# A change to a kernel

A Trainium2 kernel in raw Bass. Each change is traced through the code before it is run; then its result is given, and at the end why.

## The inputs

From the reference program:

~~~python
kernel_name = 'mk_macaron_d1_jaxref_r4_aebc8a'
_drawn_inputs = setup_inputs
def setup_inputs(seed: int=0):
    np.random.seed(seed)
    _w = jnp.asarray
    def _L0_attn_setup():
        import jax, jax.numpy as jnp
        import numpy as np
        NUM_HEADS = 16
        LN_EPS = 1e-05
        FEAT_EPS = 0.0001
        key = jax.random.key(seed)
        ks = jax.random.split(key, 4)
        B, L, D = (2, 512, 256)
        scale = 0.02
        return {'x': jax.random.normal(ks[0], (B, L, D), dtype=jnp.float32), 'Wqkv': jax.random.normal(ks[1], (3 * D, D), dtype=jnp.float32) * scale, 'bqkv': jnp.zeros((3 * D,), dtype=jnp.float32), 'Wout': jax.random.normal(ks[2], (D, D), dtype=jnp.float32) * scale, 'bout': jnp.zeros((D,), dtype=jnp.float32), 'gamma': jnp.ones((D,), dtype=jnp.float32), 'beta': jnp.zeros((D,), dtype=jnp.float32)}
    _L0_attn_in = _L0_attn_setup()
    def _L0_ffn_setup():
        import jax, jax.numpy as jnp
        import numpy as np
        BLOCK = 16
        _GRID = jnp.array([0.0, 0.5, 1.0, 1.5, 2.0, 3.0, 4.0, 6.0], dtype=jnp.float32)
        _MID = jnp.array([0.25, 0.75, 1.25, 1.75, 2.5, 3.5, 5.0], dtype=jnp.float32)
        def fp4_quant_dequant(x):
            shape = x.shape
            xb = x.reshape(shape[:-1] + (shape[-1] // BLOCK, BLOCK))
            scale = jnp.max(jnp.abs(xb), axis=-1, keepdims=True) / 6.0
            scale = jnp.maximum(scale, jnp.float32(1e-12))
            xn = xb / scale
            idx = jnp.searchsorted(_MID, jnp.abs(xn))
            q = _GRID[idx] * jnp.sign(xn) * scale
            return q.reshape(shape)
        def fp4_linear(x, w):
            xq = fp4_quant_dequant(x)
            wq = fp4_quant_dequant(w)
            return jnp.einsum('bsk,nk->bsn', xq, wq)
        key = jax.random.key(seed)
        k1, k2, k3, k4 = jax.random.split(key, 4)
        H, I = (256, 704)
        x = jax.random.normal(k1, (4, 1024, H), dtype=jnp.float32)
        w_gate = jax.random.normal(k2, (I, H), dtype=jnp.float32) * 0.02
        w_up = jax.random.normal(k3, (I, H), dtype=jnp.float32) * 0.02
        w_down = jax.random.normal(k4, (H, I), dtype=jnp.float32) * 0.02
        return {'x': x, 'w_gate': w_gate, 'w_up': w_up, 'w_down': w_down}
    _L0_ffn_in = _L0_ffn_setup()
    _d = {'L0_attn_x': _L0_attn_in['x'], 'L0_attn_Wqkv': _L0_attn_in['Wqkv'], 'L0_attn_bqkv': _L0_attn_in['bqkv'], 'L0_attn_Wout': _L0_attn_in['Wout'], 'L0_attn_bout': _L0_attn_in['bout'], 'L0_attn_gamma': _L0_attn_in['gamma'], 'L0_attn_beta': _L0_attn_in['beta'], 'L0_ffn_w_gate': _L0_ffn_in['w_gate'], 'L0_ffn_w_up': _L0_ffn_in['w_up'], 'L0_ffn_w_down': _L0_ffn_in['w_down']}
    _x0 = _d['L0_attn_x']
    _d['L0_attn_x'] = jax.random.normal(jax.random.fold_in(jax.random.key(seed), 1), (16, 1024, 256), dtype=_x0.dtype)
    del _x0
    return _d
def setup_inputs(seed=0):
    import zlib
    import numpy as np
    out = dict(_drawn_inputs(seed))
    spreads = {'L0_attn_bqkv': (0.0, 0.1),
     'L0_attn_bout': (0.0, 0.1),
     'L0_attn_gamma': (1.0, 0.2),
     'L0_attn_beta': (0.0, 0.1)}
    factors = {'L0_ffn_w_gate': 3.281, 'L0_ffn_w_up': 3.259, 'L0_ffn_w_down': 3.286}
    for name, (base, spread) in spreads.items():
        noise = np.random.default_rng([zlib.crc32(name.encode()), seed]).standard_normal(out[name].shape)
        drawn = base * np.exp(spread * noise) if base else spread * noise
        out[name] = jnp.asarray(drawn.astype(out[name].dtype))
    for name, factor in factors.items():
        out[name] = (out[name] * factor).astype(out[name].dtype)
    return out
~~~

## The kernel

This version passes the check below. Parts that the changes do not touch are left out, as marked.

~~~python
from contextlib import ExitStack
from dataclasses import dataclass
from typing import Callable
import math
import concourse.bass as bass
from concourse import mybir
F32 = mybir.dt.float32
F16 = mybir.dt.float16
BF16 = mybir.dt.bfloat16
I16 = mybir.dt.int16
I32 = mybir.dt.int32
ALU = mybir.AluOpType
# ... lines 13 to 20 left out
BLK = 16
XB = D // BLK
HB = INNER // BLK
HEADS, E = 16, 16
LN_EPS = 1e-5
FEAT_EPS = 1e-4
MIN_SCALE = 1e-12
EXP_MASK = 0x7F800000
HALF_MIN = 2.0 ** -14
TO_CODE = 1.5 * 2.0 ** 32
RPOW2_BITS = float((2 * 127 + 14) << 23)
WS = 2.0 ** 13
HL = 2 * INNER
HLC = HL // P
HIC = -(-INNER // P)
GU_SLICES = [(0, 512), (512, 1024), (1024, 2 * INNER)]
def blocks(ap):
    return ap.rearrange("p (b k) -> p b k", k=BLK)
def over_block(ap, n):
    return ap.unsqueeze(2).to_broadcast([ap.shape[0], n, BLK])
def column(ap, t):
    return ap[:, bass.ds(t, 1)]
def valid(t, n):
    return not isinstance(t, int) or 0 <= t < n
TURN = 8
ATTN_TURN = 4
def in_order(eng, step, first, end):
    for i in range(first, end):
        step(eng, i, i % 2)
def in_turns(eng, step, first, end, turn):
    with eng.Fori(first, end - turn + 1, turn) as i:
        for k in range(turn):
            step(eng, i + k, (first + k) % 2)
FIRST, DEPTH = 12, 6
def stages(eng, N, ffn_0, attn, ffn_1, ffn_ahead=6):
    first, ahead = FIRST, 4
    def loop_end(n_ahead, begin, turn):
# ... lines 58 to 68 stand in the diff
        ffn_1(eng, k - 6, k % 2)
    in_order(eng, ffn_1, 1, first)
    in_turns(eng, ffn_1, first, loop_end(6, first, TURN), TURN)
    in_order(eng, ffn_1, loop_end(6, first, TURN), N + DEPTH)
def macaron(nc, x, wqkv, bqkv, wout, bout, gamma, beta, wg, wu, wd, out):
    B, L, _ = x.shape
    N = B * L // P
    CH = L // P
    x_t = x.rearrange("b (c p) d -> (b c) p d", p=P)
    out_t = out.rearrange("b (c p) d -> (b c) p d", p=P)
    with ExitStack() as whole:
        def sem(name):
            return whole.enter_context(nc.semaphore(name))
        def sbuf(name, shape, dt=F32, scope=whole):
            return scope.enter_context(nc.sbuf_tensor(name, shape, dt))
        x_sb = sbuf("x_sb", [P, N, D])
        wgu_hi = sbuf("wgu_hi", [P, DC, 2 * INNER], F16)
        wgu_lo = sbuf("wgu_lo", [P, DC, 2 * INNER], F16)
        wd_hi = sbuf("wd_hi", [P, HLC, D], F16)
        wd_lo = sbuf("wd_lo", [P, HIC, D], F16)
        unscale = sbuf("unscale", [P, 4])
        ident = sbuf("ident", [P, P])
        ident16 = sbuf("ident16", [P, P], F16)
        minus_half = sbuf("minus_half", [P, 2])
        eps = sbuf("eps", [P, 1])
        minus_one = sbuf("minus_one", [P, 1])
        offsets = sbuf("offsets", [P, 2])
        A = attention_constants(sbuf, N)
        area = (nc.sbuf_base + 31) // 32 * 32
        sbuf("stage_area", [P, (nc.sbuf_usable_end - nc.sbuf_base) // 4 - 16])
        def at(name, offset, shape, dt=F32):
            return nc.alloc_sbuf_tensor_at(name, shape, dt, offset=area + offset)
        x_loaded, stored = sem("x_loaded"), sem("stored")
        attn_added = sem("attn_added")
        ffn_sems = {n: sem("ffn_" + n) for n in FFN_SEMS}
        attn_sems = {n: sem("attn_" + n) for n in ATTN_SEMS}
        scratch = x_sb[:].rearrange("p n d -> p (n d)")
# ... lines 106 to 112 left out
        def _(sp):
            ffn_step = of_ffn_0.sync
            in_order(sp, ffn_step, -9, -8)
            of_ffn.load_gate_up(sp)
            in_order(sp, ffn_step, -8, -7)
            of_ffn.load_down(sp)
            in_order(sp, ffn_step, -7, -6)
            of_attn.load(sp)
            in_order(sp, ffn_step, -6, -5)
            of_attn.load_v(sp, 0, 4)
            in_order(sp, ffn_step, -5, -4)
            of_attn.load_v(sp, 4, 8)
            in_order(sp, ffn_step, -4, -3)
            of_attn.load_rows(sp)
            in_order(sp, ffn_step, -3, 1)
            in_order(sp, ffn_step, 1, 2)
            of_ffn.turn_hi(sp)
            of_ffn.turn_lo(sp)
            in_order(sp, ffn_step, 2, 8)
            for k in range(4):
                of_attn.turn(sp, k)
# ... lines 134 to 139 left out
        def _(dve):
# ... lines 141 to 144 left out
            in_order(dve, ffn_step, -6, -3)
# ... lines 146 to 149 left out
            in_order(dve, ffn_step, -3, -2)
# ... lines 151 to 153 left out
            in_order(dve, ffn_step, -2, -1)
            of_attn.tops(dve)
            in_order(dve, ffn_step, -1, 0)
# ... lines 157 to 161 left out
            in_order(dve, ffn_step, 0, 1)
            of_ffn.lower(dve, 2)
            in_order(dve, ffn_step, 1, 3)
# ... lines 165 to 169 left out
        def _(pool):
# ... lines 171 to 173 left out
            in_order(pool, ffn_step, -6, -4)
            of_ffn.quotients(pool, 0)
            of_ffn.quotients(pool, 1)
            in_order(pool, ffn_step, -4, -1)
            of_attn.centre(pool)
            in_order(pool, ffn_step, -1, 0)
            of_ffn.quotients(pool, 2)
            in_order(pool, ffn_step, 0, 2)
            of_attn.lower(pool)
            in_order(pool, ffn_step, 2, FIRST)
            stages(pool, N, ffn_step, of_attn_steps.gpsimd, of_ffn_1.gpsimd)
        @block.scalar
        def _(act):
            ffn_step = of_ffn_0.scalar
            of_attn.masks(act)
            in_order(act, ffn_step, -6, -4)
            of_ffn.rounds(act, 0)
            of_ffn.rounds(act, 1)
            in_order(act, ffn_step, -4, -2)
# ... lines 193 to 195 left out
            in_order(act, ffn_step, -2, 0)
            of_ffn.rounds(act, 2)
            in_order(act, ffn_step, 0, 1)
            of_attn.upper(act)
            of_ffn.upper(act, 2)
            in_order(act, ffn_step, 1, FIRST)
            stages(act, N, ffn_step, of_attn_steps.scalar, of_ffn_1.scalar)
        @block.tensor
        def _(pe):
# ... lines 205 to 208 left out
            in_order(pe, ffn_step, -6, 1)
# ... lines 210 to 212 left out
            in_order(pe, ffn_step, 1, 4)
            of_ffn.down_turned(pe)
            in_order(pe, ffn_step, 4, 5)
            in_order(pe, ffn_step, 5, FIRST)
# ... lines 217 to 249 left out
class AttentionWeights:
# ... lines 251 to 263 left out
    turn: Callable
    turned: Callable
def prepare_ffn(nc, sem, scratch, wg, wu, wd, wgu_hi, wgu_lo, wd_hi, wd_lo, unscale, ident, ident16, minus_half, eps, minus_one, offsets):
# ... lines 267 to 271 left out
    with ExitStack() as scope:
# ... lines 273 to 364 left out
        def values(dve, w):
            dve.wait_ge(odd_ready, w + 1)
            mark(nc.vector.tensor_scalar(q[w].bitcast(I16), odd[w].bitcast(I16), TO_CODE, TO_CODE, ALU.add, ALU.subtract))
# ... lines 368 to 449 left out
FFN_SEMS = ("added", "neg_mean", "var", "var_eps", "rstd", "shift", "xn", "x_scale_hi", "x_scale_lo", "x_split", "turn", "xT_even", "xT_odd",
            "gate_done", "up_done", "silu", "h", "h_scale_hi", "h_unscale", "h_scale_lo", "h_split", "hT_even", "hT_odd",
            "down_done", "h_top", "h_pow2", "h_rpow2", "amax", "scale", "inv", "y", "quarter", "odd", "q")
X_AHEAD = 4
W = INNER + D
def ffn_places(**first):
    places, at = {}, 45696
    for name, size in (("h_unscale", 512), ("neg_mean", 4), ("var", 4), ("rstd", 4), ("shift", 4), ("scale", 4 * (W // BLK)), ("h_scale_hi", 2 * HB), ("h_scale_lo", 4 * HB), ("h_top", 4), ("h_pow2", 4), ("h_rpow2", 4)):
# ... lines 458 to 463 left out
FFN_PLACES = (ffn_places(hT=(0, 2816), h_hl=(5632, 8448), q=(11264, 13184), hx=(15104, 18944), y=22784, quarter=26624, odd=28544, silu=30464, xT=(33280, 34304),
                         x_hl=(35328, 36352), squares=(37376, 37888), scaled_x=38400, x_scale_hi=(38912, 38944), x_scale_lo=(38976, 39040)),
              ffn_places(hT=(3712, 6528), h_hl=(9344, 12160), silu=14976, xT=(17792, 18816), x_hl=(19840, 20864), q=(21888, 23808), quarter=25728, odd=27648, y=29568,
                         hx=(38272, 33408), squares=(42112, 42624), scaled_x=43136, x_scale_hi=(43648, 43680), x_scale_lo=(43712, 43776)))
def ffn(nc, S, T, at, N, half, x_sb, x_t, out_t, wgu_hi, wgu_lo, wd_hi, wd_lo, unscale, minus_half, eps, minus_one, offsets,
        x_loaded, attn_added, stored):
    base, round_base = half * N, half * (N + X_AHEAD)
    with ExitStack() as scope:
# ... lines 472 to 480 left out
        rstd, shift = pair("rstd", [P, 1]), pair("shift", [P, 1])
# ... lines 482 to 495 left out
        xT = pair("xT", [P, 2 * DC, P], F16)
# ... lines 497 to 506 left out
        def ready(eng, name, t, k=1, per=1):
            eng.wait_ge(S[name], (t + base) * per + k)
        def freed(eng, name, t, bufs, per=1):
            before = t + base - bufs + 1
            if not (isinstance(before, int) and before <= 0):
                eng.wait_ge(S[name], before * per)
        def turned(eng, name, t, par):
            eng.wait_ge(S[name + ("_even", "_odd")[par]], (t + base - par) * 8 + 16)
        def turned_before(eng, name, t, par):
            if not (isinstance(t + base, int) and t + base < 2):
                turned(eng, name, t - 2, par)
        def round_ready(eng, name, r):
            eng.wait_ge(S[name], r + X_AHEAD + round_base + 1)
        def round_freed(eng, name, r, bufs):
            before = r + X_AHEAD + round_base - bufs + 1
            if not (isinstance(before, int) and before <= 0):
                eng.wait_ge(S[name], before)
# ... lines 524 to 529 left out
        def load(sp, t):
            if not (isinstance(t, int) and t == 0):
                sp.wait_ge(x_loaded, t * 16)
                sp.sem_inc(S["turn"], 1)
            sp.dma_start(x_sb[:, t, :], x_t[t]).then_inc(x_loaded, 16)
        def sync_step(sp, i, par):
            tx, th, tl, to = i + 2, i - 2, i + 9, i - 6
# ... lines 537 to 539 left out
            if valid(tx, N):
                ready(sp, "x_split", tx)
                sp.sem_inc(S["turn"], 1)
                freed(sp, "up_done", tx, 2)
                sp.sem_inc(S["turn"], 1)
                sp.dma_start_transpose(xT[par][:], x_hl[par][:]).then_inc(S["xT" + even_odd], 16)
            if valid(th, N):
                ready(sp, "h_split", th)
                sp.sem_inc(S["turn"], 1)
                freed(sp, "down_done", th, 2)
                sp.sem_inc(S["turn"], 1)
                sp.dma_start_transpose(hT[par][:], h_hl[par][:]).then_inc(S["hT" + even_odd], 16)
            if half == 1 and valid(to, N):
                ready(sp, "added", to)
                sp.sem_inc(S["turn"], 1)
                sp.dma_start(out_t[to], x_sb[:, to, :]).then_inc(stored, 16)
        def vector_step(dve, i, par):
            oth = 1 - par
            th, tx, ta = i, i + X_AHEAD, i - 4
# ... lines 559 to 563 left out
            if valid(tx - 1, N):
                ready(dve, "x_scale_hi", tx - 1)
                nc.vector.tensor_tensor(x_scale_lo[oth][:], scale[oth][:, HB:], x_scale_hi[oth][:], ALU.subtract).then_inc(S["x_scale_lo"], 1)
            if front:
                if valid(th, N):
                    ready(dve, "h", th)
                if valid(tx, N):
                    ready(dve, "xn", tx)
# ... lines 572 to 581 left out
            if valid(ta, N):
                ready(dve, "down_done", ta)
                ready(dve, "h_unscale", ta)
                nc.vector.scalar_tensor_tensor(x_sb[:, ta, :], ps_down[:, 0:D], column(h_unscale, ta), x_sb[:, ta, :], ALU.mult, ALU.add).then_inc(S["added"], 1)
# ... lines 586 to 588 left out
            if valid(tx, N):
                freed(dve, "x_split", tx, 2)
# ... lines 591 to 593 left out
            if back:
# ... lines 595 to 597 left out
                if valid(tx - 1, N):
                    freed(dve, "x_split", tx - 1, 2)
                nc.vector.tensor_scalar(q[oth][:, back].bitcast(I16), odd[:, back].bitcast(I16), TO_CODE, TO_CODE, ALU.add, ALU.subtract).then_inc(S["q"], 1)
# ... lines 601 to 608 left out
            if valid(th, N):
                ready(dve, "h_pow2", th)
                nc.vector.tensor_scalar(h_rpow2[par][:].bitcast(I32), h_pow2[par][:].bitcast(I32), -1.0, RPOW2_BITS, ALU.mult, ALU.add).then_inc(S["h_rpow2"], 1)
        def gpsimd_step(pool, i, par):
            th, tx, ts = i - 2, i + 2, i + 5
            oth = 1 - par
            if valid(ts, N):
                ready(pool, "var", ts)
                freed(pool, "xn", ts, 2)
                nc.gpsimd.tensor_tensor(rstd[oth][:], var[oth][:], eps[:], ALU.add).then_inc(S["var_eps"], 1)
            if valid(tx, N):
                round_ready(pool, "q", i - 2)
                ready(pool, "x_scale_lo", tx)
                turned_before(pool, "xT", tx, par)
                nc.gpsimd.tensor_tensor(blocks(x_hl[par][:, 0:D]), blocks(q[par][:, INNER:]), over_block(x_scale_hi[par][:], XB), ALU.mult)
            if valid(ts, N):
                ready(pool, "var_eps", ts)
                nc.gpsimd.tensor_tensor(rstd[oth][:], rstd[oth][:], minus_half[:, 0:1], ALU.pow).then_inc(S["rstd"], 1)
            if valid(tx, N):
                nc.gpsimd.tensor_tensor(blocks(x_hl[par][:, D:]), blocks(q[par][:, INNER:]), over_block(x_scale_lo[par][:], XB), ALU.mult).then_inc(S["x_split"], 1)
            if valid(ts, N):
                ready(pool, "rstd", ts)
                pool.sem_inc(S["turn"], 1)
                nc.gpsimd.tensor_scalar(shift[oth][:], neg_mean[oth][:], 16.0, rstd[oth][:], ALU.mult, ALU.mult).then_inc(S["shift"], 1)
            if valid(th, N):
                round_ready(pool, "q", i - 2)
                ready(pool, "h_scale_lo", th)
                turned_before(pool, "hT", th, par)
                nc.gpsimd.tensor_tensor(blocks(h_hl[par][:, 0:INNER]), blocks(q[par][:, 0:INNER]), over_block(h_scale_hi[par][:], HB), ALU.mult)
                nc.gpsimd.tensor_tensor(blocks(h_hl[par][:, INNER:]), blocks(q[par][:, 0:INNER]), over_block(h_scale_lo[par][:], HB), ALU.mult).then_inc(S["h_split"], 1)
        def scalar_step(act, i, par):
            oth = 1 - par
            tg, ts, tm, tn = i, i - 1, i + 6, i + 5
# ... lines 642 to 650 left out
            if valid(tm, N):
                if half == 1 and isinstance(tm, int) and tm == 0:
                    for even_odd in ("_even", "_odd"):
                        act.wait_ge(T["xT" + even_odd], N * 8)
                if half == 0:
                    act.wait_ge(x_loaded, (tm + 1) * 16)
                else:
                    act.wait_ge(attn_added, tm + 1)
                freed(act, "shift", tm, 2)
                nc.scalar.activation(scaled_x[:], x_sb[:, tm, :], ACT.Copy, scale=-1.0 / (16.0 * D), accum_out=neg_mean[par][:]).then_inc(S["neg_mean"], 1)
            if valid(tm, N):
                ready(act, "neg_mean", tm)
                freed(act, "var_eps", tm, 2)
            if valid(ts, N):
                ready(act, "h_rpow2", ts)
                freed(act, "h_split", ts, 2)
                nc.scalar.activation(h_scale_hi[oth][:], scale[oth][:, 0:HB], ACT.Copy, scale=h_rpow2[oth][:]).then_inc(S["h_scale_hi"], 1)
                nc.scalar.activation(column(h_unscale, ts), h_pow2[oth][:], ACT.Copy, scale=unscale[:, 2:3]).then_inc(S["h_unscale"], 1)
            if valid(tm, N):
                nc.scalar.activation(squares[par][:], x_sb[:, tm, :], ACT.Square, bias=neg_mean[par][:], scale=1.0 / 16.0, accum_out=var[par][:]).then_inc(S["var"], 1)
            if valid(tn, N):
                if half == 1 and isinstance(tn, int) and tn < 2:
                    act.wait_ge(T["v_done"], N)
                    act.wait_ge(T["k_odd"], N + tn - 1)
                ready(act, "shift", tn)
                round_freed(act, "y", i + 1, 2)
            if back:
                round_ready(act, "quarter", i - 1)
                round_freed(act, "q", i - 1, 1)
                if half == 1 and isinstance(i, int) and i == 1 - X_AHEAD:
                    act.wait_ge(T["num_done"], N)
                nc.scalar.activation(odd[:, back], quarter[:, back], ACT.Identity, bias=offsets[:, 1:2], scale=HALF_MIN / 4.0).then_inc(S["odd"], 1)
            if valid(tn, N):
                nc.scalar.activation(hx[oth][:, INNER:], x_sb[:, tn, :], ACT.Identity, bias=shift[oth][:], scale=rstd[oth][:]).then_inc(S["xn"], 1)
        def tensor_step(pe, i, par):
            tg, td = i, i - 4
            if valid(tg, N):
                if half == 1 and isinstance(tg, int) and tg == 0:
                    pe.wait_ge(T["kv_first"], N)
                    pe.wait_ge(T["o_ready"], N)
                turned(pe, "xT", tg, par)
# ... lines 692 to 694 left out
                for s, (a, b) in enumerate(GU_SLICES):
                    for n, (c, w, k) in enumerate(terms):
                        last = nc.tensor.matmul(ps_gu[par][:, a:b], xT[par][:, c, :], w[:, k, a:b], start=(n == 0), stop=(n == len(terms) - 1))
# ... lines 698 to 700 left out
            if valid(td, N):
                if half == 1 and isinstance(td, int) and td == 0:
                    pe.wait_ge(T["z_gamma"], N)
                turned(pe, "hT", td, par)
                freed(pe, "added", td, 1)
# ... lines 706 to 710 left out
ATTN_SEMS = ("sums", "stats", "var", "rstd", "shift", "xn", "x_hi", "x_split", "turn", "xT_even", "xT_odd", "qk_done", "relu", "exp", "feat", "k_even", "k_odd",
             "q_feat", "q_rows", "v_done", "v_nat", "v_own", "v_eo_even", "v_eo_odd", "kT_done", "k_nat", "scores_done", "masked", "kv_done", "kv_first", "kv_second",
             "mid", "before", "num_done", "den", "rden", "o_ready", "o_hi", "o_split", "oT_even", "oT_odd", "proj_done",
             "z_sums", "z_stats", "z_gamma", "x_beta", "consts", "w_turned")
PAIRS = P // (2 * E)
VW = E + 1
QT = 3 * DC
@dataclass
class Constants:
# ... lines 720 to 722 left out
    o_scale: object
# ... lines 724 to 737 left out
def attention_constants(sbuf, N):
    def sb(name, shape, dt=F32):
        return sbuf("attn_" + name, shape, dt)
    return Constants(sb("w_hi", [P, QT + DC, DC, P], F16), sb("w_lo", [P, QT + DC, DC, P], F16), sb("unscale", [P, 2]), sb("o_scale", [P, 3]), sb("one", [P, 1]),
# ... lines 742 to 744 left out
ATTN_PLACES = {"o": 8352, "oT": (1024, 2048), "o_hl": (9376, 4096), "mid": (5632, 6176), "before": (6720, 7264), "first": 7808, "second": 11264, "k_nat": 12352, "zg": 13376,
               "k_eo": (15104, 17152), "scores": 19200, "v_nat": (23296, 24384), "v_eo": (25472, 27648), "q_feat": (29824, 30848), "q_rows": (31872, 33920),
               "expo": (35968, 38016), "xT": (40064, 41088), "x_hl": (42112, 43136), "xn": 44160,
               "bn6": 45184, "z_bn6": 45216, "mv": (45248, 45280), "rstd": (45376, 45408), "shift": (45440, 45472),
               "den": 45568, "rden": 45632}
def attention(nc, S, at, N, x_sb, A, ident, minus_half, eps, F, attn_added, set_up):
    unscale, o_scale, one, rows, causal, diag, even, odd, of_pair, of_pair_eps, eps2, own, ones3, bout3, feat_eps, keep = (
        A.unscale, A.o_scale, A.one, A.rows, A.causal, A.diag, A.even, A.odd, A.of_pair, A.of_pair_eps, A.eps2, A.own, A.ones3, A.bout3, A.feat_eps, A.keep)
    with ExitStack() as scope:
# ... lines 754 to 758 left out
            return scope.enter_context(nc.psum_tensor("attn_" + name, shape, dt))
        bn6 = sb("bn6", [P, 6])
        mv = pair("mv", [P, 4])
        rstd = pair("rstd", [P, 2])
        shift = pair("shift", [P, 1])
        xn = sb("xn", [P, D])
        x_hl = pair("x_hl", [P, 2 * D], F16)
        xT = pair("xT", [P, 2 * DC, P], F16)
        expo = pair("expo", [P, 2 * DC, P])
        q_feat = pair("q_feat", [P, DC, P])
        q_rows = pair("q_rows", [P, DC, 2, P])
        k_eo = pair("k_eo", [P, DC, 2, 2, SUB])
        k_nat = sb("k_nat", [P, D])
        v_nat = pair("v_nat", [P, 2, HEADS // 2, VW])
        v_eo = pair("v_eo", [P, 2, 2, HEADS // 2, VW])
        scores = sb("scores", [P, 2, DC, 2, 2, SUB])
        first, second = sb("first", [P, DC, PAIRS, VW]), sb("second", [P, DC, PAIRS, VW])
        mid = pair("mid", [P, DC, PAIRS, VW])
        before = pair("before", [P, DC, PAIRS, VW])
        den, rden = sb("den", [P, HEADS]), sb("rden", [P, HEADS])
        o = sb("o", [P, D])
        o_hl = pair("o_hl", [P, 2 * D], F16)
        oT = pair("oT", [P, 2 * DC, P], F16)
        z_bn6 = sb("z_bn6", [P, 6])
        zg = sb("zg", [P, D])
        ps_qk = psum("ps_qk", [P, 2 * DC, P])
        ps_kT_first = psum("ps_kT_first", [P, 512])
        ps_sc = psum("ps_sc", [P, 2, DC, 2, 2, SUB])
        ps_v_second = psum("ps_v_second", [P, 512])
        ps_num = psum("ps_num", [P, 2, 512])
        ps_z = psum("ps_z", [P, 512])
        def ready(eng, name, t, k=1, per=1):
            eng.wait_ge(S[name], t * per + k)
        def freed(eng, name, t, bufs, per=1):
            before = t - bufs + 1
            if not (isinstance(before, int) and before <= 0):
# ... lines 795 to 800 stand in the diff
            return slice(u * SUB // 2, (u + 1) * SUB // 2)
        ps_kT, ps_v = ps_kT_first[:, 0:D], ps_v_second[:, 0:D]
        WIDE = DC * PAIRS * VW
        num = ps_num[:, :, 0:WIDE].rearrange("p g (h w) -> p g h w", w=VW)
        def half_state(s):
            return (ps_kT_first, ps_v_second)[s][:, D:D + WIDE]
        def by_head(ap):
            return ap.rearrange("p c k w -> p (c k) w")
        def own_head():
            return own[:].rearrange("p c k -> p (c k)").unsqueeze(2).to_broadcast([P, DC * PAIRS, VW])
        def placed(eng, t, par):
            eng.wait_ge(S[("v_eo_even", "v_eo_odd")[par]], (t - par) * 16 + 32)
        def turned(eng, name, t, par):
            eng.wait_ge(S[name + ("_even", "_odd")[par]], (t - par) * 8 + 16)
        def turned_before(eng, name, t, par):
            if not (isinstance(t, int) and t < 2):
                turned(eng, name, t - 2, par)
        def sync_step(sp, i, par):
            tx, tv, to, oth = i + 3, i + 1, i - 1, 1 - par
            even_odd = ("_even", "_odd")[oth]
            if valid(tv, N):
                ready(sp, "v_nat", tv)
                sp.sem_inc(S["turn"], 1)
                freed(sp, "num_done", tv, 2)
                sp.sem_inc(S["turn"], 1)
                for a in range(2):
                    sp.dma_start(v_eo[oth][half(a), 1 - a, a], v_nat[oth][half(1 - a), a]).then_inc(S["v_eo" + even_odd], 16)
# ... lines 828 to 841 stand in the diff
            ts, tf, tm, tz, ta = i + 4, i + 1, i - 1, i - 3, i - 4
# ... lines 843 to 857 stand in the diff
                nc.vector.tensor_tensor(scores[:].rearrange("p g c s j q -> p (g c s j) q"), ps_sc[:].rearrange("p g c s j q -> p (g c s j) q"),
                                        causal[:].unsqueeze(1).to_broadcast([P, 4 * PAIRS, SUB]), ALU.mult).then_inc(S["masked"], 1)
            if valid(tz, N):
                ready(dve, "z_sums", tz)
            if valid(ts, N):
                ready(dve, "sums", ts)
            if valid(tz, N) or valid(ts, N):
                dve.sem_inc(S["turn"], 1)
            if valid(tz, N):
                nc.vector.bn_aggr(mv[oth][:, 2:4], z_bn6[:]).then_inc(S["z_stats"], 1)
            if valid(ts, N):
# ... lines 869 to 893 stand in the diff
            if valid(tm, N):
                ready(dve, "rden", tm)
                freed(dve, "o_split", tm, 1)
                if isinstance(tm, int) and tm == 0:
                    last_turned(dve, "hT_odd")
                nc.vector.tensor_tensor(o[:].rearrange("p (g h e) -> p g h e", g=2, e=E), num[:, :, :, 0:E],
# ... lines 900 to 910 stand in the diff
        def gpsimd_step(pool, i, par):
            oth = 1 - par
            tn, tx, tm, to, tb, tz = i + 3, i + 2, i - 1, i - 2, i - 3, i - 3
            if isinstance(i, int) and i == -1:
                pool.wait_ge(F["q"], N + X_AHEAD)
                for j in range(2):
                    nc.gpsimd.memset(v_nat[j][:], 1.0).then_inc(set_up, 1)
                    nc.gpsimd.memset(v_eo[j][:], 0.0).then_inc(set_up, 1)
            if isinstance(i, int) and i == 1:
                last_turned(pool, "hT_even")
                nc.gpsimd.memset(before[0][:], 0.0).then_inc(set_up, 1)
                pool.wait_ge(set_up, 5)
            if isinstance(tn, int) and tn == 0:
                pool.wait_ge(S["consts"], CONSTS)
                for j in range(2):
                    nc.gpsimd.memset(x_hl[j][:, D - 1:D], 1.0)
# ... lines 927 to 933 stand in the diff
                nc.gpsimd.tensor_scalar(k_eo[par][:, :, :, 1, :], k, FEAT_EPS, odd[:], ALU.add, ALU.mult).then_inc(S["k_odd"], 1)
            if valid(to, N):
                ready(pool, "o_hi", to)
# ... lines 937 to 945 stand in the diff
                nc.gpsimd.tensor_tensor(x_hl[par][:, D:2 * D - 1], xn[:, 0:D - 1], x_hl[par][:, 0:D - 1], ALU.subtract).then_inc(S["x_split"], 1)
# ... lines 947 to 954 stand in the diff
            if valid(tn, N) or valid(tz, N):
                nc.gpsimd.tensor_tensor(rstd[oth][:, both], mv[oth][:].rearrange("p (s two) -> p s two", two=2)[:, both, 1], eps2[:, both], ALU.add).then_inc(S["var"], 1)
                pool.wait_ge(S["var"], i + 4)
                nc.gpsimd.tensor_tensor(rstd[oth][:, both], rstd[oth][:, both], minus_half[:, both], ALU.pow).then_inc(S["rstd"], 1)
            if valid(tn, N):
                pool.wait_ge(S["rstd"], i + 4)
                pool.sem_inc(S["turn"], 1)
                nc.gpsimd.tensor_scalar(shift[oth][:], mv[oth][:, 0:1], -1.0, rstd[oth][:, 0:1], ALU.mult, ALU.mult).then_inc(S["shift"], 1)
            if valid(tb, N):
                nc.gpsimd.tensor_tensor(x_sb[:, tb, :], x_sb[:, tb, :], rows[:, 2, :], ALU.add).then_inc(S["x_beta"], 1)
        def scalar_step(act, i, par):
            oth = 1 - par
# ... lines 967 to 977 stand in the diff
                last.then_inc(S["q_rows"], 1)
            if valid(tf, N):
                if isinstance(tf, int) and tf == 0:
# ... lines 981 to 995 stand in the diff
                ready(act, "relu", tf)
# ... lines 997 to 1003 stand in the diff
            if valid(tf, N):
                ready(act, "v_nat", tf)
                freed(act, "num_done", tf, 2)
                for a in range(2):
                    last = nc.scalar.activation(v_eo[oth][half(a), a, a], v_nat[oth][half(a), a], ACT.Copy)
# ... lines 1009 to 1019 stand in the diff
        def tensor_step(pe, i, par):
            oth = 1 - par
            tf, tn, to = i + 1, i - 1, i - 2
            if valid(tf, N):
                if isinstance(tf, int) and tf == 0:
                    pe.wait_ge(S["consts"], CONSTS)
                    pe.wait_ge(S["w_turned"], 64)
                    pe.wait_ge(F["h"], N)
                turned(pe, "xT", tf, oth)
                freed(pe, "feat", tf, 1)
                terms = three_terms(xT[oth])
                for col in range(2 * DC):
                    for n, (aT, w, k) in enumerate(terms):
                        last = nc.tensor.matmul(ps_qk[:, col, :], w[:, col, k], aT, start=(n == 0), stop=(n == len(terms) - 1))
                last.then_inc(S["qk_done"], 1)
            if valid(i, N):
                if not valid(tf, N):
                    ready(pe, "feat", i)
                freed(pe, "kv_first", i, 1)
                for c in range(DC):
                    last = nc.tensor.transpose(ps_kT[:, c * P:(c + 1) * P], expo[par][:, DC + c, :], ident[:])
                last.then_inc(S["kT_done"], 1)
            if valid(tf, N):
                for n, (aT, w, k) in enumerate(terms):
                    last = nc.tensor.matmul(ps_v.rearrange("p (t m) -> p t m", t=DC), aT, w[:, 2 * DC:QT, k], start=(n == 0), stop=(n == len(terms) - 1))
                last.then_inc(S["v_done"], 1)
            if valid(tn, N):
                if isinstance(tn, int) and tn == 0:
                    pe.wait_ge(F["y"], N + X_AHEAD)
                placed(pe, tn, oth)
                ready(pe, "mid", tn)
            if valid(i, N):
                if not valid(tn, N):
                    ready(pe, "k_odd", i)
                ready(pe, "q_rows", i)
            if valid(tn, N):
                ready(pe, "masked", tn)
                for c in range(DC):
                    for r in range(PAIRS):
                        for u in range(4):
                            s, m = u // 2, u % 2
                            h = c * PAIRS + r % 2 * 2
                            nc.tensor.matmul(num[quarter(u), r // 2, h:h + 2, :], scores[:, r // 2, c, s, r % 2, quarter(m)], v_eo[oth][:, s, :, c * PAIRS + r, :],
                                             start=(c == 0 and r % 2 == 0), stop=False, skip_group_check=True)
                for c in range(DC):
                    for s, st in enumerate((before, mid)):
                        for g in range(2):
                            last = nc.tensor.matmul(num[half(s), g, c * PAIRS:(c + 1) * PAIRS, :], q_feat[oth][half(g), c, half(s)], st[oth][half(g), c],
                                                    start=False, stop=True, skip_group_check=True)
                last.then_inc(S["num_done"], 1)
            if valid(i, N):
                for c in range(DC):
                    for s in range(2):
                        for a in range(2):
                            for g in range(2):
                                last = nc.tensor.matmul(ps_sc[half(a), g, c, s], k_eo[par][half(g), c, s, a], q_rows[par][half(g), c, :, half(s)], start=True, stop=True)
                last.then_inc(S["scores_done"], 1)
            if valid(i, N):
                ready(pe, "k_nat", i)
                pe.sem_inc(S["turn"], 1)
# ... lines 1080 to 1086 left out
                last.then_inc(S["kv_done"], 1)
            if valid(to, N):
                if isinstance(to, int) and to == 0:
                    pe.wait_ge(F["added"], N)
                turned(pe, "oT", to, par)
                freed(pe, "z_gamma", to, 1)
                nc.tensor.matmul(ps_z[:, 0:D], ones3[:], bout3[:], start=True, stop=False)
                terms = three_terms(oT[par])
                for n, (aT, w, k) in enumerate(terms):
                    last = nc.tensor.matmul(ps_z[:, 0:D].rearrange("p (t m) -> p t m", t=DC), aT, w[:, QT:, k], start=False, stop=(n == len(terms) - 1))
                last.then_inc(S["proj_done"], 1)
        return Programs(sync_step, vector_step, gpsimd_step, scalar_step, tensor_step)
CONSTS = 14
def prepare_attention(nc, sem, S, scratch, CH, wqkv, bqkv, wout, bout, gamma, beta, ident, top, all_powers_at, A):
    unscale, o_scale, rows, diag, of_pair, eps2, bout3, keep = A.unscale, A.o_scale, A.rows, A.diag, A.of_pair, A.eps2, A.bout3, A.keep
# ... lines 1102 to 1132 left out
    def load_v(sp, first, end):
        for j in range(first, end):
            pair_of = slice(2 * D + j * 2 * E, 2 * D + (j + 1) * 2 * E)
            sp.dma_start(raw[j * E:(j + 1) * E, 2 * DC:QT, :], wqkv[pair_of].rearrange("(a e) k -> e a k", a=2)).then_inc(loaded, 16)
            sp.dma_start(bias_in[j * E:(j + 1) * E, 2 * DC:QT], bqkv[pair_of].rearrange("(a e) -> e a", a=2), allow_slow_non_contiguous=True).then_inc(loaded, 16)
# ... lines 1138 to 1140 left out
    def turn(sp, k):
# ... lines 1142 to 1148 left out
    def gpsimd(pool):
# ... lines 1150 to 1152 left out
        nc.gpsimd.memset(A.feat_eps[:], FEAT_EPS).then_inc(done, 1)
# ... lines 1154 to 1160 left out
        nc.gpsimd.affine_select(out=diag[:], in_=diag[:], compare_op=ALU.is_ge, fill=0.0, base=0,
                                pattern=[[0, DC], [-E, 2 * PAIRS]], channel_multiplier=1).then_inc(chosen, 1)
        pool.wait_ge(chosen, 1)
        nc.gpsimd.affine_select(out=diag[:], in_=diag[:], compare_op=ALU.is_ge, fill=0.0, base=E - 1,
                                pattern=[[0, DC], [E, 2 * PAIRS]], channel_multiplier=-1).then_inc(diag_ready, 1)
# ... lines 1166 to 1171 left out
    def centre(pool):
# ... lines 1173 to 1175 left out
        nc.gpsimd.tensor_scalar(raw[:, 0:2 * DC, D - 1], bias_in[:, 0:2 * DC], 1.0, None, ALU.add).then_inc(with_bias, 1)
        nc.gpsimd.tensor_scalar(raw[:, 2 * DC:QT, D - 1], bias_in[:, 2 * DC:QT], 0.0, None, ALU.add).then_inc(with_bias, 1)
# ... lines 1178 to 1185 left out
    def tops(dve):
# ... lines 1187 to 1189 left out
        nc.vector.tensor_tensor(A.own[:], diag[:, :, 0:PAIRS], diag[:, :, PAIRS:], ALU.add).then_inc(done, 1)
# ... lines 1191 to 1195 left out
        nc.vector.tensor_scalar(A.odd[:], A.even[:], -1.0, 1.0, ALU.mult, ALU.add).then_inc(done, 1)
        dve.wait_ge(pair_ready, 1)
        then(dve, nc.vector.tensor_tensor(of_pair[:], in_pair[:, 0:2], in_pair[:, 2:4], ALU.add))
        nc.vector.tensor_scalar(A.of_pair_eps[:], of_pair[:], FEAT_EPS, None, ALU.mult).then_inc(done, 1)
# ... lines 1200 to 1203 left out
    def powers(dve):
# ... lines 1205 to 1212 left out
        nc.vector.tensor_scalar(o_scale[:, 0:1], o_up, WS, None, ALU.mult).then_inc(done, 1)
        dve.wait_ge(step, n_step)
        nc.vector.tensor_copy(o_scale[:, 2:3], o_down).then_inc(done, 1)
        then(dve, nc.vector.tensor_scalar(o_scale[:, 1:2], pow2[:, 1:2], 1.0 / WS, o_down, ALU.mult, ALU.mult))
        nc.vector.reciprocal(z_up, o_scale[:, 1:2]).then_inc(z_up_ready, 1)
# ... lines 1218 to 1227 left out
    def bias(dve, k):
# ... lines 1229 to 1240 left out
        if k == 6:
            dve.wait_ge(step, n_step)
            mark(nc.vector.scalar_tensor_tensor(rest, part3[1], ident[0:3, 1:2], rest, ALU.mult, ALU.add))
        if k == 7:
            dve.wait_ge(zero_rows, 1)
            dve.wait_ge(step, n_step)
            nc.vector.scalar_tensor_tensor(bout3[0:3, :], spare, ident[0:3, 2:3], rest, ALU.mult, ALU.add).then_inc(done, 1)
        if k == 8:
            nc.vector.tensor_scalar(eps2[:, 1:2], z_up, LN_EPS, z_up, ALU.mult, ALU.mult).then_inc(done, 1)
    return AttentionWeights(load, load_v, load_rows, gpsimd, masks, centre, tops, tops_made, take_powers, powers, upper, lower, bias, turn, turned)
# ... lines 1251 to 1268 left out
~~~

## The check

Each version is built for the chip and then run in the instruction-level simulator with its race detector on. The run must end, and the outputs must be finite and agree with the reference within bounds. A version can fail by a data race, a semaphore race, a deadlock, NaN or inf, wrong values, a read of memory that it has not written, or a refusal by the build. The simulator fills memory that was never written with NaN and refuses most reads of bytes that still belong to an earlier tile. The race detector takes semaphore waits and drains, with what follows from them, as order. Queue order serves between TensorE's matmuls and transposes, except in the row-tile case below; on another engine it does not order a compute instruction's write after an earlier compute instruction's read, whatever the distance. It also counts as data races, when nothing orders them, two engines on one PSUM bank and 32-partition quadrant, reads included; two matmuls from different row tiles of one tiling mode into one bank and quadrant; and two Pool instructions in which different Q7 cores both read or both write the same 16 partitions, the cores being counted from each operand's start partition. A wait on an engine's compute instruction covers its earlier compute instructions. Most reads of SBUF or PSUM bytes last written under another tensor's name are refused, padding included.

## Change 1, to the kernel above

~~~diff
--- before.py
+++ after.py
@@ -58,11 +58,12 @@
         return begin + (N - n_ahead - begin) // turn * turn
     in_turns(eng, ffn_0, first, loop_end(ffn_ahead, first, TURN), TURN)
     in_order(eng, ffn_0, loop_end(ffn_ahead, first, TURN), N + DEPTH - 2 * ahead - 1)
-    for k in range(2 * ahead + 1):
+    for k in range(2 * ahead):
         ffn_0(eng, N + DEPTH - 2 * ahead - 1 + k, (k + 1) % 2)
         attn(eng, k - ahead, k % 2)
-    attn_end = loop_end(ahead, ahead + 1, ATTN_TURN)
-    in_turns(eng, attn, ahead + 1, attn_end, ATTN_TURN)
+    in_order(eng, ffn_0, N + DEPTH - 1, N + DEPTH)
+    attn_end = loop_end(ahead, ahead, ATTN_TURN)
+    in_turns(eng, attn, ahead, attn_end, ATTN_TURN)
     in_order(eng, attn, attn_end, N + ahead - 7)
     for k in range(7):
         attn(eng, N + ahead - 7 + k, (N + ahead - 7 + k) % 2)
@@ -795,6 +796,8 @@
                 eng.wait_ge(S[name], before * per)
         def last_turned(eng, name):
             eng.wait_ge(F[name], N * 8)
+        def steady(i):
+            return not isinstance(i, int) or 4 <= i < N - 4
         def half(s):
             return slice(s * SUB, (s + 1) * SUB)
         def quarter(u):
@@ -828,14 +831,16 @@
             if valid(to, N):
                 ready(sp, "o_split", to)
                 sp.sem_inc(S["turn"], 1)
-                freed(sp, "proj_done", to, 2)
-                sp.sem_inc(S["turn"], 1)
+                if not steady(i):
+                    freed(sp, "proj_done", to, 2)
+                    sp.sem_inc(S["turn"], 1)
                 sp.dma_start_transpose(oT[oth][:], o_hl[oth][:]).then_inc(S["oT" + even_odd], 16)
             if valid(tx, N):
                 ready(sp, "x_split", tx)
                 sp.sem_inc(S["turn"], 1)
-                freed(sp, "v_done", tx, 2)
-                sp.sem_inc(S["turn"], 1)
+                if not steady(i):
+                    freed(sp, "v_done", tx, 2)
+                    sp.sem_inc(S["turn"], 1)
                 sp.dma_start_transpose(xT[oth][:], x_hl[oth][:]).then_inc(S["xT" + even_odd], 16)
         def vector_step(dve, i, par):
             oth = 1 - par
@@ -843,15 +848,17 @@
             if valid(ts, N):
                 if isinstance(ts, int) and ts == 0:
                     dve.wait_ge(S["consts"], CONSTS)
-                dve.wait_ge(F["added"], ts + 1)
-                freed(dve, "stats", ts, 1)
+                    dve.wait_ge(F["added"], N - 8)
+                if not steady(i):
+                    freed(dve, "stats", ts, 1)
                 freed(dve, "shift", ts, 2)
                 nc.vector.bn_stats(bn6[:], x_sb[:, ts, :]).then_inc(S["sums"], 1)
             if valid(tz, N):
                 ready(dve, "proj_done", tz)
-                freed(dve, "z_stats", tz, 1)
-                if not (isinstance(tz, int) and tz < 2):
-                    dve.wait_ge(S["rstd"], tz + 5)
+                if not steady(i):
+                    freed(dve, "z_stats", tz, 1)
+                    if not (isinstance(tz, int) and tz < 2):
+                        dve.wait_ge(S["rstd"], tz + 5)
                 nc.vector.bn_stats(z_bn6[:], ps_z[:, 0:D]).then_inc(S["z_sums"], 1)
             if valid(tm, N):
                 ready(dve, "scores_done", tm)
@@ -869,25 +876,27 @@
                 nc.vector.bn_aggr(mv[par][:, 0:2], bn6[:]).then_inc(S["stats"], 1)
             if valid(ta, N):
                 ready(dve, "x_beta", ta)
-                dve.wait_ge(S["rstd"], ta + 7)
-                ready(dve, "z_gamma", ta)
+                if not steady(i):
+                    dve.wait_ge(S["rstd"], ta + 7)
+                    ready(dve, "z_gamma", ta)
                 nc.vector.scalar_tensor_tensor(x_sb[:, ta, :], zg[:], rstd[par][:, 1:2], x_sb[:, ta, :], ALU.mult, ALU.add).then_inc(attn_added, 1)
             if valid(i, N) and not (isinstance(i, int) and i == 0):
                 ready(dve, "mid", tm)
-                ready(dve, "kv_second", tm)
-                freed(dve, "num_done", i, 2)
+                if not steady(i):
+                    ready(dve, "kv_second", tm)
+                    freed(dve, "num_done", i, 2)
                 nc.vector.scalar_tensor_tensor(by_head(before[par][:]), by_head(mid[oth][:]), column(keep, i), by_head(second[:]), ALU.mult, ALU.add).then_inc(S["before"], 1)
             if valid(tz, N):
                 ready(dve, "z_stats", tz)
                 if valid(ta, N):
                     dve.wait_ge(attn_added, ta + 1)
                 nc.vector.scalar_tensor_tensor(zg[:], ps_z[:, 0:D], mv[oth][:, 2:3], rows[:, 1, :], ALU.subtract, ALU.mult).then_inc(S["z_gamma"], 1)
+            if valid(tm, N):
+                ready(dve, "num_done", tm)
+                nc.vector.tensor_scalar(den[:].rearrange("p (g h) -> p g h", g=2), num[:, :, :, E], 4.0 * FEAT_EPS, o_scale[:, 2:3], ALU.add, ALU.mult).then_inc(S["den"], 1)
             if valid(tf, N):
                 ready(dve, "exp", tf)
                 nc.vector.scalar_tensor_tensor(expo[oth][:], ps_qk[:], unscale[:, 0:1], expo[oth][:], ALU.mult, ALU.max).then_inc(S["feat"], 1)
-            if valid(tm, N):
-                ready(dve, "num_done", tm)
-                nc.vector.tensor_scalar(den[:].rearrange("p (g h) -> p g h", g=2), num[:, :, :, E], 4.0 * FEAT_EPS, o_scale[:, 2:3], ALU.add, ALU.mult).then_inc(S["den"], 1)
             if valid(tm, N):
                 ready(dve, "den", tm)
                 nc.vector.reciprocal(rden[:], den[:]).then_inc(S["rden"], 1)
@@ -900,11 +909,13 @@
                                         rden[:].rearrange("p (g h) -> p g h", g=2).unsqueeze(3).to_broadcast([P, 2, HEADS // 2, E]), ALU.mult).then_inc(S["o_ready"], 1)
             if valid(i, N) and not (isinstance(i, int) and i == N - 1):
                 ready(dve, "kv_done", i)
-                freed(dve, "before", i, 1)
+                if not steady(i):
+                    freed(dve, "before", i, 1)
                 nc.vector.scalar_tensor_tensor(by_head(second[:]), half_state(1).rearrange("p (h w) -> p h w", w=VW), column(keep, i + 1), own_head(), ALU.mult, ALU.mult).then_inc(S["kv_second"], 1)
             if valid(i, N):
-                ready(dve, "kv_done", i)
-                freed(dve, "mid", i, 1)
+                if not steady(i):
+                    ready(dve, "kv_done", i)
+                    freed(dve, "mid", i, 1)
                 if isinstance(i, int) and i == 0:
                     last_turned(dve, "hT_even")
                 nc.vector.tensor_tensor(by_head(first[:]), half_state(0).rearrange("p (h w) -> p h w", w=VW), own_head(), ALU.mult).then_inc(S["kv_first"], 1)
@@ -927,7 +938,8 @@
                     nc.gpsimd.memset(x_hl[j][:, 2 * D - 1:], 0.0)
             if valid(i, N):
                 ready(pool, "feat", i)
-                freed(pool, "scores_done", i, 2)
+                if not steady(i):
+                    freed(pool, "scores_done", i, 2)
                 pool.sem_inc(S["turn"], 1)
                 k = expo[par][:, DC:2 * DC, :].rearrange("p c (s t) -> p c s t", s=2)
                 nc.gpsimd.tensor_scalar(k_eo[par][:, :, :, 0, :], k, FEAT_EPS, even[:], ALU.add, ALU.mult).then_inc(S["k_even"], 1)
@@ -937,9 +949,10 @@
                 nc.gpsimd.tensor_tensor(o_hl[par][:, D:], o[:], o_hl[par][:, 0:D], ALU.subtract).then_inc(S["o_split"], 1)
             if valid(tm, N):
                 ready(pool, "kv_first", tm)
-                if not (isinstance(tm, int) and tm == 0):
-                    pool.wait_ge(S["before"], tm)
-                freed(pool, "num_done", tm, 2)
+                if not steady(i):
+                    if not (isinstance(tm, int) and tm == 0):
+                        pool.wait_ge(S["before"], tm)
+                    freed(pool, "num_done", tm, 2)
                 nc.gpsimd.tensor_tensor(by_head(mid[oth][:]), by_head(before[oth][:]), by_head(first[:]), ALU.add).then_inc(S["mid"], 1)
             if valid(tx, N):
                 ready(pool, "x_hi", tx)
@@ -947,8 +960,9 @@
             both = slice(0 if valid(tn, N) else 1, 2 if valid(tz, N) else 1)
             if valid(tn, N):
                 ready(pool, "stats", tn)
+            if valid(tn, N) and not steady(i):
                 freed(pool, "xn", tn, 2)
-            if valid(tz, N):
+            if valid(tz, N) and not steady(i):
                 ready(pool, "z_stats", tz)
                 if not (isinstance(tz, int) and tz < 2):
                     pool.wait_ge(attn_added, tz - 1)
@@ -967,11 +981,13 @@
             tn, tf, to = i + 3, i + 1, i - 2
             if valid(to, N):
                 ready(act, "o_ready", to)
-                turned_before(act, "oT", to, par)
+                if not steady(i):
+                    turned_before(act, "oT", to, par)
                 nc.scalar.activation(o_hl[par][:, 0:D], o[:], ACT.Copy).then_inc(S["o_hi"], 1)
             if valid(i, N):
                 ready(act, "feat", i)
-                freed(act, "num_done", i, 2)
+                if not steady(i):
+                    freed(act, "num_done", i, 2)
                 nc.scalar.activation(q_feat[par][:], expo[par][:, 0:DC, :], ACT.Identity, bias=feat_eps[:]).then_inc(S["q_feat"], 1)
                 for j in range(2):
                     last = nc.scalar.activation(q_rows[par][:, :, j, :], expo[par][:, 0:DC, :], ACT.Identity, bias=of_pair_eps[:, j:j + 1], scale=of_pair[:, j:j + 1])
@@ -981,15 +997,17 @@
                     act.wait_ge(S["consts"], CONSTS)
                     act.wait_ge(F["q"], N + X_AHEAD)
                 ready(act, "qk_done", tf)
-                freed(act, "q_feat", tf, 2)
-                freed(act, "q_rows", tf, 2)
-                freed(act, "k_odd", tf, 2)
-                freed(act, "kT_done", tf, 2)
+                if not steady(i):
+                    freed(act, "q_feat", tf, 2)
+                    freed(act, "q_rows", tf, 2)
+                    freed(act, "k_odd", tf, 2)
+                    freed(act, "kT_done", tf, 2)
                 nc.scalar.activation(expo[oth][:], ps_qk[:], ACT.Relu, bias=one[:], scale=unscale[:, 1:2]).then_inc(S["relu"], 1)
                 if isinstance(tf, int) and tf == 0:
                     act.wait_ge(set_up, 4)
                 ready(act, "v_done", tf)
-                freed(act, "kv_done", tf, 2)
+                if not steady(i):
+                    freed(act, "kv_done", tf, 2)
                 if not (isinstance(tf, int) and tf < 2):
                     placed(act, tf - 2, oth)
                 nc.scalar.activation(v_nat[oth][:].rearrange("p a j w -> p (a j) w")[:, :, 0:E], blocks(ps_v), ACT.Copy, scale=unscale[:, 0:1]).then_inc(S["v_nat"], 1)
@@ -997,7 +1015,8 @@
                 nc.scalar.activation(expo[oth][:], expo[oth][:], ACT.Exp, scale=-1.0).then_inc(S["exp"], 1)
             if valid(i, N):
                 ready(act, "kT_done", i)
-                freed(act, "kv_done", i, 1)
+                if not steady(i):
+                    freed(act, "kv_done", i, 1)
                 if isinstance(i, int) and i == 0:
                     act.wait_ge(F["h_split"], N)
                 nc.scalar.activation(k_nat[:], ps_kT, ACT.Identity, bias=feat_eps[:]).then_inc(S["k_nat"], 1)
@@ -1009,11 +1028,13 @@
                 last.then_inc(S["v_own"], 1)
             if valid(tn, N):
                 ready(act, "shift", tn)
-                freed(act, "x_split", tn, 1)
+                if not steady(i):
+                    freed(act, "x_split", tn, 1)
                 nc.scalar.activation(xn[:], x_sb[:, tn, :], ACT.Identity, bias=shift[oth][:], scale=rstd[oth][:, 0:1]).then_inc(S["xn"], 1)
             if valid(tn, N):
                 ready(act, "xn", tn)
-                turned_before(act, "xT", tn, oth)
+                if not steady(i):
+                    turned_before(act, "xT", tn, oth)
                 nc.scalar.activation(x_hl[oth][:, 0:D - 1], xn[:, 0:D - 1], ACT.Copy).then_inc(S["x_hi"], 1)
         def three_terms(aT):
             return [(aT[:, c], w, c % DC) for c, w in [(c, A.w_hi) for c in range(2 * DC)] + [(c, A.w_lo) for c in range(DC)]]
~~~

### Trace

1. The diff, hunk by hunk.
- `stages`: the joint stretch runs 8 pairs, then `ffn_0` at N+5, and the `attn` loop begins at 4.
- New helper `steady(i)`: true for a loop index and for integers 4 to N-5.
- Sync: `proj_done` (oT) and `v_done` (xT) waits become conditional.
- DVE: `added` is waited once, for N-8. Waits on `stats`, `z_stats`, `rstd`, `z_gamma`, `kv_second`, `num_done`, `before`, `kv_done` and `mid` become conditional. `den` moves ahead of `feat`.
- Pool: `scores_done` (k_eo), `before` and `num_done` (mid), `xn`, `z_stats` and `attn_added` (mv, rstd) become conditional.
- ACT: waits guarding o_hl, q_feat, expo, v_nat, k_nat, xn and x_hl become conditional.

2. Trip counts. N = 16*1024/128 = 128. The joint stretch runs `ffn_0` 125..132 with `attn` -4..3, then `ffn_0` 133 with parity 1, then `attn` from 4. The old ninth pair was `ffn_0` 133, `attn` 4: the same order. `loop_end(4, 4, 4)` = 4 + 120 = 124, so the loop covers 4..123. Then 124 runs in order and 125..131 run with `ffn_1`. No step is lost or doubled, and parities match. Step 124 is an integer and 124 < 124 is false, so it keeps its waits; the steady steps are exactly 4..123.

3. Is `added` >= 120 enough for `bn_stats` of x_sb[:, 120..127, :]? PE at i=2 waits `F["added"]` for N. DVE at i=3 waits `proj_done` 0, after that. The first uncovered tile, ts=120, comes at i=116. The `proj_done` wait closes it. At i=-4 DVE has already issued ta=121, so the wait for 120 is satisfiable.

4. Does `den` before `feat` make a cycle? `den` in step i needs `num_done` of i-1. In its step i, PE before that needs the `xT` i+1 and `v_eo` i-1 transfers, `feat` i, `kv_first` i-1, `mid` i-1, `masked` i-1 and `q_rows` i. `feat` i is from DVE step i-1, `masked` i-1 stands earlier in DVE step i, and `mid` needs `kv_first` i-1. None needs `feat` i+1, so there is no cycle.

5. DVE self-ordering with the waits gone. `rden` waits `den`, and that covers every DVE instruction before `den`; the `o` instruction waits `rden`, covering `feat` too. So step i-1's `bn_aggr` read of bn6 and z_bn6 is ordered before the rewrites in step i. `second` is rewritten after `before` read it, because the `den` wait lies between. `before` reads `second` of i-1 after `ready(dve, "mid", tm)`, and `mid` waited `kv_first` i-1, which follows `kv_second`. `first` is rewritten after the same `mid` wait. The old wait on `rstd` tz+5 = i+2 means pool step i-2; `freed(dve, "shift", ts, 2)` reaches pool step i-1. The read of zg in `attn_added` is covered through step i-1's `z_gamma`, which precedes `den`. `rstd[par]` comes from pool step i-1, and `x_beta` i-4 follows it there.

6. ACT and sync.
- q_feat rewrite needs `num_done` i-2: `feat` i follows `den` of step i-1, which waited it. This is what the move buys.
- q_rows needs `scores_done` i-2: DVE waited it for `masked` in step i-1, ahead of `feat` i.
- expo rewrite at i+1: `qk_done` i+1 is in PE step i. PE in step i-1 waited `q_rows` i-1, and `mid` i-2, which Pool issues after `k_odd` i-1. kT i-1 is PE's own.
- v_nat and k_nat: `v_done` i+1 and `kT_done` i follow kv i-1 on PE.
- xn: `shift` i+3 is in pool step i, after `x_split` i+2.
- x_hl: PE waited the transpose before `qk_done` i+1.
- oT and o_hl: `o_ready` carries DVE's `proj_done` wait of the same step.
- xT: `x_split` i+3 carries ACT's `v_done` i+1 wait.

7. Pool buffers. k_eo: `feat` i carries `scores_done` i-2. mid: `kv_first` i-1, the last DVE instruction of step i-1, covers `before` i-1 and the `num_done` of i-3. rstd[oth] overwrite: `x_hi` i+2 covers `xn` i+1, and `kv_first` i-1 covers `attn_added` i-5. These hold.

8. Who orders Pool's read of the z variance? The instruction `nc.gpsimd.tensor_tensor(rstd[oth][:, both], mv[oth]...[:, both, 1], eps2[:, both], ALU.add)` has `both` = 0:2 in the loop, so it reads mv[oth] columns 1 and 3. Column 3 is written by `bn_aggr(mv[oth][:, 2:4], z_bn6[:])`, which increments `z_stats` for tz = i-3 in DVE step i. `ready(pool, "z_stats", tz)` is now under `not steady(i)`.

With i=4: column 3 of mv[1] belongs to tz=1 and is written in DVE step 4. Pool's remaining waits up to that read are `feat` 4 (DVE step 3), `o_hi` 2, `kv_first` 3 (the end of DVE step 3), `x_hi` 6 and `stats` 7. `stats` 7 is ts = i+4 at DVE step 3, so it does not reach step 4.

9. Could a wait reach it indirectly? `o_hi` 2 on ACT needs `o_ready` 2, from DVE step 3. `x_hi` 6 is the end of ACT step 3, whose latest needs are `shift` 6 and PE step 3 products (`qk_done` 4, `v_done` 4, `kT_done` 3, `num_done` 2). Of DVE, those PE products need at most `masked` 2, from DVE step 3. The `turn` increments are never waited on in Pool's printed lines. Nothing reaches DVE step 4. Indeed that write itself waits `proj_done` 1, the last work of PE step 3, which Pool does not await either. The two accesses are unordered, on VectorE and GpSimd, and the Trainium skill's overview says engines synchronize only through semaphores.

10. Does a later link cover it the other way, read before write? DVE at step 4 waits `shift` 6, pool step 3, not pool step 4. So neither direction is ordered. Pool may also take the variance of tz=-1 (never written) or, later, of two tiles before, giving a wrong `rstd` for z; the race does not depend on timing.

11. Weighing. All other dropped waits are implied by kept ones; no build rule, semaphore count or cycle is disturbed. The missing `z_stats` wait recurs in all 120 steady steps, starting at attention step 4. The forecast is a data race on mv columns 2:4 between DVE's `bn_aggr` and Pool's variance read; stale values would come only after it.

Verdict before the run: it fails with a data race (chance of passing: 4 in 100).

### Result

The version failed with a data race.

~~~text
RaceCondition: Single-core race (core 0)
WRITE(attn_mv1_137) without proper synchronization with prior op READ(attn_mv1_137) which is Pool instruction #990, but this WRITE is only synchronized with Pool instructions through #983.
Prior Instruction I-5450 :  PL TensorTensor wait:S[attn_stats]>=R[Pool_tmp_5447] out=[dt.float32@attn_rstd1_139_set:[[2, 128], [1, 2]]] in=[dt.float32@attn_mv1_137_set+1:[[4, 128], [2, 2]], dt.float32@attn_eps2_set:[[2, 128], [1, 2]]] op=AluOpType.add  update:S[attn_var]++1
Current Instruction I-3013 : DVE BNStatsAggregate out=[dt.float32@attn_mv1_137_set+2:[[4, 128], [1, 2]]] in=[dt.float32@attn_z_bn6_174_set:[[6, 128], [1, 6]]]  update:S[attn_z_stats]++1
~~~

## Trying a fix

Steps 8 to 10 found it: Pool #990, I-5450, is the variance add on `attn_mv1_137` in step 4; I-3013 is DVE's `z_stats` write; #983 is the step-3 `shift`. The repair must make Pool's `z_stats` wait unconditional again; `xn` and `attn_added` can stay dropped.

~~~diff
--- before.py
+++ after.py
@@ -963,6 +963,7 @@
             if valid(tn, N) and not steady(i):
                 freed(pool, "xn", tn, 2)
+            if valid(tz, N):
+                ready(pool, "z_stats", tz)
             if valid(tz, N) and not steady(i):
-                ready(pool, "z_stats", tz)
                 if not (isinstance(tz, int) and tz < 2):
                     pool.wait_ge(attn_added, tz - 1)
~~~

Pool's read of `mv[oth]` column 3 again follows the `bn_aggr` of the same step. The write after the older read stays covered by the kept `shift` wait. No cycle arises: that `bn_aggr` stands before `den` and needs only `proj_done` i-3 from PE step i-1 and earlier Pool work. The risk is another dropped wait hidden behind this race; the printed paths, among them those through `den`, `mid`, `feat` and `kv_first`, cover the others. Chance of passing: 90 in 100.

The patched version passed the check.

The pass confirms that the restored `z_stats` wait removes the reported race, and the check finds no second one; the patched version was not run on a chip. It cures the fault and gives up one dropped wait. The forecast's "needs only `proj_done` i-3" is too narrow: DVE also waits `scores_done` i-1 before that `bn_aggr`, again from PE step i-1, so no cycle follows. The message itself does not name step 4. No other dropped wait was tested alone.

## Why change 1 failed

The deciding rule, that engines are ordered only by semaphores, comes from the Trainium skill's architecture overview. Before the change, `ready(pool, "z_stats", tz)` stood under `if valid(tz, N)` alone and protected the read of `mv[oth]` column 3. A chip can be harmed: a Pool read that comes first takes an old variance, giving a wrong z `rstd`. That was not run.

The trace in hindsight. The forecast before the first run was right. Steps 8 to 10 decided it and hold: no Pool wait reaches DVE's z `bn_aggr` of the same step, and DVE's `shift` wait stops at Pool step i-1. Recounted: steady steps 4 to 123 are 120; `stats` 7 comes from DVE step 3; `proj_done` 1 from PE step 3; `shift` 6 from Pool step 3. The trace named no second fault. Its finding that the other dropped waits are implied is supported by the patched version, which keeps them dropped and passes. No deciding step rested on left-out lines.

To carry over. When waits are dropped as implied in a steady loop, take each operand's full column range and find, for every part, which kept wait reaches the instruction that writes it; a wait on one half of a shared tile may reach only the step before.
